# A change to a kernel

A Trainium2 kernel in raw Bass. Each change is traced through the code before it is run; then its result is given, and at the end why.

## The inputs

The reference program's inputs, by name, type and shape:

~~~text
L0_attn_hidden_states: float32 [4, 512, 256]
L0_attn_Wq: float32 [256, 256]
L0_attn_bq: float32 [256]
L0_attn_Wk: float32 [256, 64]
L0_attn_bk: float32 [64]
L0_attn_Wv: float32 [256, 64]
L0_attn_bv: float32 [64]
L0_attn_Wo: float32 [256, 256]
L0_attn_bo: float32 [256]
L0_ffn_ln_w: float32 [256]
L0_ffn_ff_ln_w: float32 [256]
L0_ffn_wq: float32 [256, 2048]
L0_ffn_wk: float32 [256, 512]
L0_ffn_wv: float32 [256, 512]
L0_ffn_wo: float32 [2048, 256]
L0_ffn_wg: float32 [256, 16]
L0_ffn_w1: float32 [16, 256, 256]
L0_ffn_w3: float32 [16, 256, 256]
L0_ffn_w2: float32 [16, 256, 256]
L1_attn_q_kernel: float32 [256, 2048]
L1_attn_k_kernel: float32 [256, 512]
L1_attn_v_kernel: float32 [256, 512]
L1_attn_out_kernel: float32 [2048, 256]
L1_ffn_in_gamma: float32 [256]
L1_ffn_in_beta: float32 [256]
L1_ffn_agg_w: float32 [256, 256]
L1_ffn_agg_b: float32 [256]
L1_ffn_pn_gamma: float32 [256]
L1_ffn_pn_beta: float32 [256]
L1_ffn_d1_w: float32 [256, 1024]
L1_ffn_d1_b: float32 [1024]
L1_ffn_d2_w: float32 [1024, 256]
L1_ffn_d2_b: float32 [256]
L1_ffn_bc_w: float32 [256, 256]
L1_ffn_bc_b: float32 [256]
L1_ffn_gate_w: float32 [256, 256]
L1_ffn_gate_b: float32 [256]
L1_ffn_out_gamma: float32 [256]
L1_ffn_out_beta: float32 [256]
~~~

## The kernel

This version passes the check below. Parts that the changes do not touch are left out, as marked.

~~~python
import itertools
import numpy as np
import concourse.bass as bass
from concourse import mybir
from contextlib import ExitStack
P = 128
B, S, D = 4, 512, 256
T = S // P
NT = B * T
KC = D // P
E, TOPK, H = 16, 4, 256
HC = H // P
# ... lines 13 to 18 left out
QW = 512
# ... lines 20 to 22 left out
KD = SKV * SD
# ... lines 24 to 30 left out
CAP = B * S
SPARE = E * CAP
BLOCKS = B * S * TOPK // P + E - 1
# ... lines 34 to 41 left out
class Count:
    def __init__(self, sem):
        self.sem, self.n = sem, 0
    def up(self, by=1):
        self.n += by
        return (self, self.n)
    def now(self):
        return (self, self.n)
class Gate:
    def __init__(self, eng):
        self.eng, self.met = eng, {}
    def wait_ge(self, *values):
        flat, most = list(values), {}
        while flat:
            v = flat.pop()
            if isinstance(v, list):
# ... lines 58 to 60 left out
        for count, value in most.items():
# ... lines 62 to 73 left out
        self.before, self.full, self.free = (bank.empty, bank.uses - 1), (bank.filled, bank.uses), (bank.empty, bank.uses)
# ... lines 75 to 85 left out
        self.ap, self.after, self.users = ap, after, []
# ... lines 87 to 95 left out
    def __init__(self, kind, of=None):
        self.kind, self.of = kind, of
# ... lines 98 to 103 left out
def cols(c0, n):
    return slice(c0, c0 + n)
class Plan:
    def __init__(self, nc, io, out, ctx):
        self.nc, self.io, self.out, self.ctx = nc, io, out, ctx
        self.order = []
        self.scalar_made, self.vector_made, self.pool_made = (self.count(n) for n in ("scalar_made", "vector_made", "pool_made"))
# ... lines 111 to 113 left out
        self.res = top("res", [P, NT, D])
        self.ident = top("ident", [P, P])
        self.half = top("minus_half", [P, NT])
# ... lines 117 to 119 left out
        self.first_sum = nc.dram_tensor("first_sum", (B * S + P, D), F32, kind="Internal").ap()
        self.second_sum = nc.dram_tensor("second_sum", (B * S + P, D), F32, kind="Internal").ap()
        self.res_saved = self.second_sum[0:B * S, :].rearrange("(t p) d -> t p d", p=P)
        self.sorted = nc.dram_tensor("sorted", (SPARE + P, ROW), F32, kind="Internal").ap()
        self.earlier, self.every = top("earlier", [P, P], BF16), top("every", [P, P], BF16)
# ... lines 125 to 131 stand in the diff
        self.res_ready = [None] * NT
        self.values_weighed = self.count("values_weighed")
    def count(self, name):
        return Count(self.ctx.enter_context(self.nc.semaphore(name)))
    def allocator(self, stack, prefix, side="left"):
        def sb(name, shape, dt=F32):
            return stack.enter_context(self.nc.sbuf_tensor(f"{prefix}_{name}", shape, dt, side=side))
        return sb
    def step(self, kind, of=None):
        s = Step(kind, of)
        self.order.append(s)
        return s
    def constants(self):
        s = self.step("constants")
        s.zeroed = self.pool_made.up()
        s.made = [self.pool_made.up() for _ in range(2)]
        self.constants_made = s.made[-1]
        s.filled = [self.pool_made.up() for _ in range(2)]
        s.earlier_made, s.rows_made, s.tokens_made = (self.pool_made.up() for _ in range(3))
# ... lines 151 to 154 left out
    def load(self, b):
        s = self.step("load")
        s.b, s.count = b, self.count(f"res_loaded{b}")
        self.res_ready[b * T:(b + 1) * T] = [s.count.up(16)] * T
    def fence(self):
        s = self.step("fence")
        s.after = [(b.empty, b.uses) for b in self.banks]
        s.after += [c.now() for c in (self.scalar_made, self.vector_made, self.pool_made)]
        self.boundary = s.after
        return s.after
    def fetch(self, pieces):
        s = self.step("fetch")
        i = self.stage.n % 2
        slot = self.stage.take()
        s.pieces = [(view(slot.ap[rows, :]), src) for rows, view, src in pieces]
        s.count, s.after = self.stage_loaded[i], slot.after
        slot.loaded = s.count.up(16 * len(pieces))
        return slot
    def split(self, slot, width, hi, lo, after=None, view=lambda a: a):
        s = self.step("split")
        s.raw, s.hi, s.lo, s.loaded, s.after = view(slot.ap[:, 0:width]), hi, lo, slot.loaded, after
        s.hi_made, s.lo_made = self.scalar_made.up(), self.pool_made.up()
        slot.users.append(s.lo_made)
        return s.lo_made
    def norm_buffers(self, sb, name, parts=P, tiles=T):
        n = Phase()
        n.p, n.n = parts, tiles
        n.st, n.mv = sb(name + "_st", [parts, tiles, 6]), sb(name + "_mv", [parts, tiles, 2])
        n.ve, n.rs = sb(name + "_ve", [parts, tiles]), sb(name + "_rs", [parts, tiles])
        n.read = []
        return n
    def statistics(self, norm, tiles, eps, ready):
        s = self.step("statistics")
        s.norm, s.tiles, s.eps, s.ready, s.after = norm, tiles, eps, ready, norm.read
        s.summed = [self.vector_made.up() for _ in tiles]
        s.aggregated = [self.vector_made.up() for _ in tiles]
        s.padded, s.rooted = self.vector_made.up(), self.pool_made.up()
        norm.read = [s.padded]
# ... lines 193 to 206 left out
    def attention(self, ph, wide, roomy, ahead):
        nc, io = self.nc, self.io
        stack = ExitStack()
        sb = self.allocator(stack, f"p{ph}", ("left", "right")[ph % 2])
        A = Phase()
        A.wide = wide
        A.hd = hd = 128 if wide else 64
        A.nk = nk = KW // hd
# ... lines 215 to 217 left out
        A.scale = 1.0 / float(np.sqrt(hd))
        def fetch_qkv(c):
            return self.fetch([(slice(0, P), into(0, QW, WQKV), chunks(wq[:, c * QW:(c + 1) * QW])),
                               (slice(0, P), into(QW, KW, WQKV), chunks(wk[:, c * KW:(c + 1) * KW])),
                               (slice(0, P), into(QW + KW, KW, WQKV), chunks(wv[:, c * KW:(c + 1) * KW]))])
        def fetch_o(c):
            rows = KV * hd
            return self.fetch([(slice(i * hd, (i + 1) * hd),
# ... lines 226 to 229 left out
        if not roomy:
            yield
        fence = self.boundary if roomy else self.fence()
        A.n_all = sb("n_tiles", [P, 4 * D])
# ... lines 234 to 236 left out
        A.w_hi, A.w_lo = (sb(f"w_{s}", [P, 2, KC * WQKV], F32R) for s in ("hi", "lo"))
        A.o_hi, A.o_lo = (sb(f"o_{s}", [P, 2, KV * D], F32R) for s in ("hi", "lo"))
        A.cs, A.sn = sb("cos", [P, T, hd]), sb("sin", [P, T, hd])
        A.lnw = sb("lnw", [P, KC])
        A.mask = sb("mask", [P, 2 * P if wide else S], BF16)
        if not wide:
            self.blank_rows(A, ph)
        s = self.step("attention_constants", A)
        s.after, s.count = fence, self.count(f"p{ph}_const")
        s.cos, s.sin = (io["rope1_cos"], io["rope1_sin"]) if wide else (io["rope0_cos"], io["rope0_sin"])
        s.norm_w = None if wide else io["L0_ffn_ln_w"]
        A.const = s.count.up(32 if wide else 48)
        s.zeroed, A.masked = self.pool_made.up(), self.pool_made.up()
        if wide:
            A.masked = self.pool_made.up()
# ... lines 252 to 258 left out
        if roomy:
            yield
            if ph:
                self.fence()
        A.aT_hi, A.aT_lo = (sb(f"aT_{s}", [P, B, KC, S], F32R) for s in ("hi", "lo"))
# ... lines 264 to 268 left out
        k_st = Ring([sb(f"k{i}", [P, 2, 2, S], F32R)[:, :, :, :] for i in range(2)])
        prob = Ring([sb(f"prob{i}", [P, S])[:, :] for i in range(8)])
# ... lines 271 to 274 left out
        A.r2 = sb("rms", [P, T])
# ... lines 276 to 282 left out
        def norm_batch(b):
            tiles = [b * T + t for t in range(T)]
            ready = [self.res_ready[i] for i in tiles]
            rooted = self.statistics(norm, [self.res[:, i, :] for i in tiles], LN_EPS, ready)
# ... lines 287 to 293 left out
            else:
                s.b, s.count, s.unread = b, self.count(f"p{ph}_saved{b}"), ph == 0
                s.saved = self.saved[b] = s.count.up(16)
                s.r2_read = r2_read[0]
                s.squared = [self.vector_made.up() for _ in range(3)]
                s.rms = self.pool_made.up()
                s.centred = [self.vector_made.up() for _ in tiles]
                s.made = [self.scalar_made.up() for _ in tiles]
                for i, u in zip(tiles, s.centred):
                    self.res_ready[i] = u
# ... lines 304 to 311 left out
        def prepare(c, b, unit):
            if c == 0:
                for _ in normed.pop(b):
# ... lines 315 to 323 left out
        def products_of(c, b, unit, t, rotated):
# ... lines 325 to 339 left out
            k.q_sum, k.k_sum = self.pool_made.up(), self.pool_made.up()
# ... lines 341 to 450 left out
        for n_u, (c, b) in enumerate(units):
# ... lines 452 to 476 left out
            for n_step, (t, g) in enumerate(steps):
                if c == 0 and b + 2 < B and n_step * 8 // len(steps) in (0, 2, 4, 6) and n_step % (len(steps) // 4) == 0:
                    next(normed[b + 2])
# ... lines 480 to 536 left out
        self.routing = itertools.chain(*routing)
        stack.close()
    def blank_rows(self, A, ph):
        s = self.step("blank", A)
        s.zeroed, A.blanked = self.pool_made.up(), self.vector_made.up()
        s.after = self.tables_made
        A.blank_count = self.count(f"p{ph}_blanked")
    def clear(self, A, e):
        s = self.step("clear", A)
        s.e, s.after = e, self.sorted_read
        self.sorted_clear = A.blank_count.up(16)
    def router(self, ph, rows, b, w_free, sorted_clear):
# ... lines 549 to 566 left out
        s.count, s.after, s.tables = self.count(f"p{ph}_lnw"), w_free, self.tables_made
# ... lines 568 to 572 left out
        R.saved = [self.count(f"p{ph}_summed{i}") for i in range(2)]
        R.sent = [self.count(f"p{ph}_sent{i}") for i in range(len(rows))]
        R.free = w_free
        R.n, R.read, R.all_saved, R.all_sent = 0, Phase(), [], []
        R.read.norm = R.read.small = None
        R.counted = R.started
        return R
    def route(self, R, tiles, ring, wait):
# ... lines 581 to 584 left out
        s.tiles, s.ready, s.after = tiles, [self.res_ready[i] for i in tiles], R.read.norm
        s.kept, s.keep_after = R.saved[R.n % 2], self.summed_read
# ... lines 587 to 589 left out
        for i in tiles:
            self.res_ready[i] = [self.res_ready[i], R.all_saved[-1]]
        yield
        s = self.step("route_mean", R)
        s.tiles, s.squared, s.slots = tiles, squared, slots
# ... lines 595 to 598 left out
        s.n, s.padded, s.after = n, padded, R.read.norm
        s.rooted = rooted = self.pool_made.up()
        yield
        s = self.step("route_scale", R)
        s.tiles, s.rooted, s.slots = tiles, rooted, slots
        R.read.norm = made = [self.vector_made.up() for _ in tiles][-1]
# ... lines 605 to 619 left out
        s.n, s.use, s.after = n, logits, R.read.small
# ... lines 621 to 637 left out
        R.counted, R.read.small = s.use.free, [s.placed, s.use.free]
# ... lines 639 to 651 left out
    def experts(self, ph, ahead):
        io = self.io
        stack = ExitStack()
        sb = self.allocator(stack, f"p{ph}", ("left", "right")[ph % 2])
        yield
# ... lines 657 to 662 stand in the diff
        A.day = sb("day", [P, 2])
        A.start = sb("start", [P, 2, E])
        A.iota = sb("iota", [P, 2 + 2 * E + TOPK * TOPK - 1], I32)
        h_in = Ring([sb(f"h_in{i}", [P, ROW])[:, :] for i in range(6)])
# ... lines 667 to 671 left out
        A.gate = sb("gate", [P, LATER])
        A.pick = sb("pick", [P, E])
        A.over = sb("over", [P, E, TOPK * TOPK - 1])
        A.cnt, A.ov, A.end, A.beg, A.lo, A.inn, A.w1 = (sb(n, [P, E]) for n in ("cnt", "ov", "end", "beg", "lo", "inn", "w1"))
        A.cum = sb("cum", [P, E, E])
        A.three, A.sums, A.list = sb("three", [P, 3, E]), sb("sums", [P, 3]), sb("list", [P, 2])
# ... lines 678 to 684 stand in the diff
        h_loaded = [self.count(f"p{ph}_h{i}") for i in range(6)]
        s = self.step("expert_tables", A)
        s.after = fence
        s.upto = [self.pool_made.up() for _ in range(2)]
        s.iotas = [self.pool_made.up() for _ in range(5)]
        A.tables = [self.vector_made.up() for _ in range(3)]
# ... lines 691 to 698 left out
        self.boundary = list(self.boundary) + R.all_sent
        block = {}
        def fetch_block(i):
# ... lines 702 to 706 left out
            o.loaded = s.count.up(16)
            s.list = A.rows_listed if i >= E else None
            self.sorted_read = o.loaded
# ... lines 710 to 731 left out
        def down_block(i):
# ... lines 733 to 738 left out
            s.count, s.before = A.add_count[i % 2], A.added[i % 2]
            A.added[i % 2] = s.count.up(16)
            o.y.users.append(A.added[i % 2])
            o.slot.users.append(A.added[i % 2])
        A.add_count, A.added = [self.count(f"p{ph}_add{i}") for i in range(2)], [list(R.all_saved), list(self.saved)]
# ... lines 744 to 759 left out
        for i in range(BLOCKS):
# ... lines 761 to 770 left out
            if i:
                down_block(i - 1)
            if i + 4 < BLOCKS:
                fetch_block(i + 4)
            if i + 2 < BLOCKS:
# ... lines 776 to 788 stand in the diff
        stack = ExitStack()
        sb = self.allocator(stack, f"p{ph}", ("left", "right")[ph % 2])
        A = Phase()
        PRE = "L0_attn_"
        WW = D + 2 * KD + D
        QK = D + KD
        A.w_hi, A.w_lo = (sb(f"w_{s}", [P, KC, WW], F32R) for s in ("hi", "lo"))
        A.b_raw, A.sign, A.fill = sb("b_raw", [2, QK]), sb("sign", [2, 1]), sb("fill", [2, S])
        A.b_hi, A.b_st, A.ones = sb("b_hi", [2, QK], F32R), sb("b_st", [2, QK], F32R), sb("ones", [2, S], F32R)
        A.bv, A.bo = sb("bv", [P, KD]), sb("bo", [P, D])
        def put(c0, n):
            return lambda a: a[:, 0:KC * WW].rearrange("p (c n) -> p c n", c=KC)[:, :, c0:c0 + n]
        slot = self.fetch([(slice(0, P), put(0, D), chunks(io[PRE + "Wq"])),
                           (slice(0, P), put(D, KD), chunks(io[PRE + "Wk"])),
                           (slice(0, P), put(D + KD, KD), chunks(io[PRE + "Wv"])),
                           (slice(0, P), put(D + 2 * KD, D), chunks(io[PRE + "Wo"]))])
        s = self.step("small_constants", A)
        s.after, s.count = self.boundary, self.count(f"p{ph}_const")
# ... lines 807 to 813 left out
        for to, x in (by_group(0, D), by_group(D, KD), (lambda a: a[..., QK:WW], lambda a: a[..., QK:WW])):
            w_ready.append(self.split(slot, KC * WW, to(A.w_hi[:, :, :]), to(A.w_lo[:, :, :]), view=lambda a, x=x: x(as_chunks(a))))
        s = self.step("small_bias", A)
        s.loaded = const
        s.parts = [(lambda a, f=to: f(a[:, :]), lambda a, f=x: f(a[:, :])) for to, x in (by_group(0, D), by_group(D, KD))]
        s.filled, _, s.signed = (self.pool_made.up() for _ in range(3))
        s.ones = self.scalar_made.up()
        s.rounded = [self.scalar_made.up() for _ in s.parts]
        ones, b_ready = s.ones, [s.ones] + [self.vector_made.up() for _ in s.parts]
        yield
        fence = self.fence()
        A.q_st = [sb(f"q_st{i}", [P, SKV, S], F32R) for i in range(2)]
        A.k_st = [sb(f"k_st{i}", [P, SKV, S], F32R) for i in range(2)]
        v_aug = Ring([sb(f"v_aug{i}", [P, T, SKV, VR])[:, :, :, :] for i in range(2)])
        s = self.step("small_ones", A)
        s.after, s.ones, s.count = fence, ones, self.count(f"p{ph}_ones")
        ones_there = s.count.up(16 * 2 * KV)
        uT_hi, uT_lo = (Ring([sb(f"uT_{s}{i}", [P, KC, S], F32R)[:, :, :] for i in range(1)]) for s in ("hi", "lo"))
        qp = Ring([sb(f"qp{i}", [P, 2, S], F32R)[:, :, :] for i in range(2)])
        qp_saved = [self.count(f"p{ph}_save{i}") for i in range(2)]
        A.nmax = sb("nmax", [P, 2, T, KV, 2])
        A.nm_hi = sb("nm_hi", [P, T, KV, 2], F32R)
        A.nm_two = sb("nm_two", [P, 2, T, KV, 2, 2])
        A.nm_p = [sb(f"nm_p{i}", [2 * 8, S], F32R) for i in range(2)]
        A.zero = sb("zero", [P, S], BF16)
        prT = Ring([sb(f"prT{i}", [P, S])[:, :] for i in range(12)])
        o_sb = Ring([sb(f"o_sb{i}", [P, S])[:, :] for i in range(2)])
        rsum = Ring([sb(f"rsum{i}", [P, T, KV])[:, :, :] for i in range(2)])
        o_tm = Ring([sb(f"o_tm{i}", [P, T, D])[:, :, :] for i in range(2)])
        oT_hi, oT_lo = (Ring([sb(f"oT_{s}{i}", [P, KC, S], F32R)[:, :, :] for i in range(1)]) for s in ("hi", "lo"))
# ... lines 844 to 847 left out
        stacked = [[self.count(f"p{ph}_qk{i}_{part}") for part in range(2)] for i in range(2)]
        nm_stored = [self.count(f"p{ph}_nm{i}") for i in range(2)]
        stack_ready, stack_read, v_aug_of, v_ready, o_tm_of, o_made, nm_done = {}, {}, {}, {}, {}, {}, {}
        nmax_read, nm_p_read, two_read = [None, None], [None, None], [None, None]
        def values_fill():
            s = self.step("small_fills", A)
            s.v_aug = [x.ap for x in v_aug.slots]
            s.v_zeroed, s.v_made = [], []
            for _ in range(2):
                s.v_zeroed.append(self.pool_made.up())
                s.v_made.append(self.pool_made.up())
            A.v_filled = s.v_made[-1]
            A.zeroed = self.pool_made.up()
        rooted, pace = {}, [None]
        def measure(b):
            tiles = [b * T + t for t in range(T)]
            rooted[b] = self.statistics(norms[b], [self.res[:, i, :] for i in tiles], LN_EPS, [self.res_ready[i] for i in tiles])
        def prelude(b, ring):
            slots, made = [], []
            for t in range(T):
                s = self.step("small_normed", A)
                s.norm, s.t, s.i, s.rooted, s.slot = norms[b], t, b * T + t, rooted[b], n_tile.take()
                s.ready = self.res_ready[s.i]
# ... lines 871 to 885 left out
            saved = []
            for c0, width, tile in ((D, KD, None), (0, P, 0), (P, P, 1)):
# ... lines 888 to 899 left out
                saved.append(f.count.up(32 if tile is None else 64))
                f.pp.users.append(saved[-1])
# ... lines 902 to 904 left out
            for part, groups in enumerate((slice(0, 2), slice(2, SKV))):
                for r in range(KV):
                    s = self.step("small_stack", A)
                    s.b, s.k_saved, s.saved, s.free, s.groups, s.count = b, saved[0], saved, stack_read.get(b - 2), groups, stacked[b % 2][part]
# ... lines 909 to 939 left out
        def peaks_of_all():
            store = None
            for b in range(B):
                for qt in range(4):
                    steps = maxima(b, qt)
                    if store:
                        for _ in range(4):
                            next(steps)
# ... lines 948 to 953 left out
        def tick():
            for item in list(later):
# ... lines 956 to 1004 left out
        def tail(b):
# ... lines 1006 to 1015 left out
            for t in range(T):
                s = self.step("small_out", A)
                s.t, s.i, s.use, s.oh, s.ol, s.ready = t, b * T + t, wring.take(), oh.ap, ol.ap, o_ready
                s.res_ready, s.const = self.res_ready[s.i], const
                self.res_ready[s.i] = self.pool_made.up()
                yield
                yield
# ... lines 1023 to 1033 stand in the diff
            next(peaks, None)
        for b in range(B):
            def beside():
                if b + 1 < B:
                    yield from prelude(b + 1, wring)
# ... lines 1039 to 1045 left out
            for qt in range(4):
                for n, _ in enumerate(attend(b, qt)):
                    next(peaks, None)
                    if n % 2:
                        next(side, None)
# ... lines 1051 to 1057 left out
    def thought(self, ph, final, roomy, ahead):
        io = self.io
        stack = ExitStack()
        sb = self.allocator(stack, f"p{ph}", ("left", "right")[ph % 2])
        A = Phase()
        PRE = "L1_ffn_"
        slot = self.fetch([(slice(0, P), lambda a: a[:, 0:KC * D].rearrange("p (c n) -> p c n", c=KC),
                            chunks(io[PRE + "gate_w"]))])
        if not roomy:
            yield
        fence = self.boundary if roomy else self.fence()
        A.gw_hi, A.gw_lo = (sb(f"gw_{s}", [P, KC * D], F32R) for s in ("hi", "lo"))
        A.agg, A.bc = sb("agg", [P, KC, D]), sb("bc", [P, KC, D])
        A.d1, A.d2 = sb("d1", [P, KC, HH]), sb("d2", [P, HN, D])
        A.d1b = sb("d1b", [P, HN])
        A.gb, A.og, A.ob = sb("gb", [P, D]), sb("og", [P, D]), sb("ob", [P, D])
        A.rows = {k: sb("r_" + k, [B, D]) for k in ("in_gamma", "in_beta", "agg_b", "pn_gamma", "pn_beta", "d2_b", "bc_b")}
        A.sel = sb("sel", [B, B, P])
        s = self.step("thought_constants", A)
        s.after, s.first, s.count = fence, self.count(f"p{ph}_first"), self.count(f"p{ph}_const")
        first, const = s.first.up(64), s.count.up(16 * 11)
        s.zeroed, A.sel_made = self.pool_made.up(), self.pool_made.up()
        if roomy:
# ... lines 1081 to 1083 left out
        A.u = sb("u", [P, NT, D])
        A.gt = sb("gate", [P, NT, D])
        uT_hi, uT_lo = (Ring([sb(f"uT_{s}{i}", [P, KC, S], F32R)[:, :, :] for i in range(2)]) for s in ("hi", "lo"))
        A.last = sb("last", [B, D])
        A.th, A.nrm = sb("thought", [B, D]), sb("nrm", [B, D])
        A.tT = sb("tT", [P, KC, B])
        A.hid, A.hid2 = sb("hid", [P, HN, B]), sb("hid2", [P, HN, B])
        A.bc4 = sb("bc4", [B, D])
        A.bcast = sb("bcast", [P, B, D])
        norm_last, norm, nrm4 = (self.norm_buffers(sb, "ll", tiles=B), self.norm_buffers(sb, "ln", tiles=T - 1),
                                 self.norm_buffers(sb, "l4", parts=B, tiles=1))
# ... lines 1095 to 1097 left out
        def layer_norm(stats, tiles):
            ready = [self.res_ready[i] for i in tiles]
            rooted = self.statistics(stats, [self.res[:, i, :] for i in tiles], LN_EPS, ready)
            s = self.step("thought_normed", A)
            s.norm, s.tiles, s.ready, s.rooted = stats, tiles, ready, rooted
            s.made = [self.vector_made.up() for _ in tiles]
# ... lines 1104 to 1115 stand in the diff
            tiles = [b * T + t for t in range(T)]
            ready, _ = yield from self.feature_major([A.u[:, i, :] for i in tiles], [u_ready[i] for i in tiles], wring,
                                                     hi.ap, lo.ap, after=[hi.after, lo.after])
            for t, i in enumerate(tiles):
                s = self.step("gate", A)
# ... lines 1121 to 1128 left out
            for i in tiles:
                self.res_ready[i] = self.pool_made.up()
# ... lines 1131 to 1135 left out
        def beside(n):
            for _ in range(n):
                next(back, None)
        def ln4(dst, src, ready, gamma, beta, loaded):
            rooted = self.statistics(nrm4, [src], FFN_EPS, [ready])
            s = self.step("thought_ln", A)
            s.norm, s.dst, s.src, s.gamma, s.beta, s.loaded, s.rooted = nrm4, dst, src, gamma, beta, loaded, rooted
# ... lines 1143 to 1146 left out
        read = {"tT": None, "hid": None, "hid2": None}
# ... lines 1148 to 1151 left out
        def linear(w, ready, loaded, bias, dst):
            s = self.step("thought_linear", A)
            s.w, s.ready, s.use, s.bias, s.dst = w, [ready, loaded], cring.take(), bias, dst
            read["tT"] = s.use.full
            return s.use.free
        if not roomy:
# ... lines 1158 to 1167 left out
        for step in range(4):
            n1 = ln4(A.nrm[:, :], A.th[:, :], thr, A.rows["pn_gamma"], A.rows["pn_beta"], const)
            s = self.step("thought_bias", A)
            s.ready = n1
# ... lines 1172 to 1177 stand in the diff
            s.gelu = read["hid"] = self.scalar_made.up()
            if step == 0:
                ahead()
            beside(BESIDE[1])
# ... lines 1182 to 1188 left out
        s.ready = [g_ready[i] for i in range(NT)]
        gated = [self.scalar_made.up() for _ in range(NT)]
# ... lines 1191 to 1196 left out
        out_count = self.count(f"p{ph}_out")
        weighted, out_rooted = {}, {}
        def weight(b):
            s = self.step("weight", A)
            s.b, s.ready = b, [gated[b * T + T - 1], b_ready[b]]
            for i in range(b * T, (b + 1) * T):
                weighted[i] = self.pool_made.up()
# ... lines 1204 to 1212 left out
        for b in range(B):
# ... lines 1214 to 1219 left out
            s.res_ready = [self.res_ready[i] for i in range(b * T, (b + 1) * T)]
            s.scaled = [self.vector_made.up() for _ in range(T)]
            s.made = [self.vector_made.up() for _ in range(T)]
            for t in range(T):
                self.res_ready[b * T + t] = s.made[t]
# ... lines 1225 to 1232 left out
    def whole(self):
        def ahead_of(ph):
            return lambda: next(runs[ph + 1]) if ph + 1 < len(runs) else None
# ... lines 1236 to 1241 left out
        self.boundary = []
        self.load(0)
        next(runs[0])
# ... lines 1245 to 1251 left out
def tensor_program(pe, plan):
# ... lines 1253 to 1256 left out
    for s in plan.order:
        A = s.of
# ... lines 1259 to 1266 left out
        elif s.kind in ("q_product", "q_rotate"):
# ... lines 1268 to 1288 left out
        elif s.kind == "scores":
# ... lines 1290 to 1294 left out
            for i, (qp, kp) in enumerate(((0, 0), (4, 0), (0, 1))):
                for h in s.heads:
                    rows = slice(0, P) if A.wide else cols(h.j % 2 * A.hd, A.hd)
# ... lines 1298 to 1456 left out
        elif s.kind == "block_turn":
            o = s.o
            w.wait_ge(o.turned.before, o.loaded)
# ... lines 1460 to 1488 left out
def scalar_program(act, plan):
    w = Gate(act)
    made = plan.scalar_made.sem
    for s in plan.order:
        A = s.of
        if s.kind == "fence":
            w.wait_ge(*s.after)
        elif s.kind == "split":
            w.wait_ge(s.loaded, s.after)
# ... lines 1498 to 1501 left out
        elif s.kind == "normed":
            for t, i in enumerate(s.tiles):
                w.wait_ge(s.centred[t], s.rms, s.slots[t].after)
                act.activation(s.slots[t].ap, plan.res[:, i, :], ACT.Copy, scale=A.r2[:, t:t + 1]).then_inc(made)
# ... lines 1506 to 1526 left out
        elif s.kind == "small_bias":
            w.wait_ge(s.loaded, s.filled)
# ... lines 1529 to 1560 left out
        elif s.kind == "route_square":
            for t, i in enumerate(s.tiles):
                w.wait_ge(s.ready[t], s.after, s.slots[t].after)
                act.activation(s.slots[t].ap[:, 0:D], plan.res[:, i, :], ACT.Square, accum_out=A.ms[:, t:t + 1]).then_inc(made)
# ... lines 1565 to 1585 left out
def vector_program(dve, plan):
    w = Gate(dve)
    made = plan.vector_made.sem
    res = plan.res
    for s in plan.order:
        A = s.of
        if s.kind == "fence":
            w.wait_ge(*s.after)
        elif s.kind == "statistics":
# ... lines 1595 to 1599 left out
            for i in range(n.n):
                w.wait_ge(s.summed[i])
                dve.bn_aggr(n.mv[:, i, :], n.st[:, i, :]).then_inc(made)
            w.wait_ge(s.aggregated[-1])
            dve.tensor_scalar(n.ve[:, :], n.mv[:, :, 1], s.eps, None, ALU.add).then_inc(made)
# ... lines 1605 to 1607 left out
        elif s.kind == "normed":
# ... lines 1609 to 1614 left out
            dve.tensor_scalar(n.ve[:, :], n.ve[:, :], RMS_EPS, None, ALU.add).then_inc(made)
            for t, i in enumerate(s.tiles):
                w.wait_ge(None if s.unread else s.saved, s.ready[t])
# ... lines 1618 to 1625 left out
        elif s.kind in ("q_rotate", "k_rotate"):
# ... lines 1627 to 1671 left out
        elif s.kind == "project_out":
            w.wait_ge(s.use.full, s.res_ready)
            dve.tensor_tensor(res[:, s.i, :], s.use.ap[:, 0:D], res[:, s.i, :], ALU.add).then_inc(s.use.free[0].sem)
# ... lines 1675 to 1679 left out
        elif s.kind == "small_bias":
            for made_hi, (out, x) in zip(s.rounded, s.parts):
                w.wait_ge(made_hi, s.signed, s.loaded)
                dve.scalar_tensor_tensor(out(A.b_st), out(A.b_hi).bitcast(F32), A.sign[:, 0:1], x(A.b_raw), ALU.mult, ALU.add).then_inc(made)
# ... lines 1684 to 1712 left out
        elif s.kind == "small_out":
            w.wait_ge(s.use.full, s.res_ready)
            dve.tensor_tensor(res[:, s.i, :], s.use.ap[:, 0:D], res[:, s.i, :], ALU.add).then_inc(s.use.free[0].sem)
        elif s.kind == "thought_normed":
            n = s.norm
            for t, i in enumerate(s.tiles):
                w.wait_ge(s.rooted, s.ready[t])
                dve.tensor_scalar(A.u[:, i, :], res[:, i, :], n.mv[:, t, 0:1], n.rs[:, t:t + 1],
                                  ALU.subtract, ALU.mult).then_inc(made)
        elif s.kind == "gate":
            w.wait_ge(s.use.full, s.const)
            dve.tensor_tensor(A.gt[:, s.i, :], s.use.ap[:, 0:D], A.gb[:, :], ALU.add).then_inc(s.use.free[0].sem)
        elif s.kind == "thought_ln":
            n = s.norm
            w.wait_ge(s.loaded, s.aggregated)
            dve.scalar_tensor_tensor(s.dst, s.src, n.mv[:, 0, 0:1], s.gamma[:, :], ALU.subtract, ALU.mult).then_inc(made)
            w.wait_ge(s.rooted, s.scaled)
            dve.scalar_tensor_tensor(s.dst, s.dst, n.rs[:, 0:1], s.beta[:, :], ALU.mult, ALU.add).then_inc(made)
        elif s.kind == "thought_linear":
            w.wait_ge(s.use.full)
            dve.tensor_tensor(s.dst[:, :], s.use.ap[0:B, 0:D], s.bias[:, :], ALU.add).then_inc(s.use.free[0].sem)
# ... lines 1734 to 1737 left out
        elif s.kind == "thought_bias":
            w.wait_ge(s.ready)
            dve.tensor_tensor(A.th[:, :], A.th[:, :], A.rows["d2_b"][:, :], ALU.add).then_inc(made)
        elif s.kind == "thought_up":
            w.wait_ge(s.use.full, s.hid_read)
            dve.tensor_tensor(A.hid[:, :, :], s.use.ap[:, 0:HN * B].rearrange("p (h b) -> p h b", h=HN),
                              A.d1b[:, :].unsqueeze(2).to_broadcast([P, HN, B]), ALU.add).then_inc(s.use.free[0].sem)
        elif s.kind == "thought_down":
            w.wait_ge(s.use.full, s.biased)
            dve.tensor_tensor(A.th[:, :], s.use.ap[0:B, 0:D], A.th[:, :], ALU.add).then_inc(s.use.free[0].sem)
        elif s.kind == "add_out":
            for n, i in enumerate(s.tiles):
                w.wait_ge(s.ready[n])
                dve.tensor_tensor(A.u[:, i, :], A.u[:, i, :], A.gt[:, i, :], ALU.add).then_inc(made)
        elif s.kind == "thought_out":
# ... lines 1753 to 1757 left out
            for t in range(T):
                i = s.b * T + t
                w.wait_ge(s.scaled[t], s.res_ready[t])
                dve.scalar_tensor_tensor(res[:, i, :], A.u[:, i, :], n.rs[:, t:t + 1], res[:, i, :],
                                         ALU.mult, ALU.add).then_inc(made)
# ... lines 1763 to 1765 left out
        elif s.kind == "blank":
            w.wait_ge(s.zeroed, s.after)
            dve.tensor_copy(A.blank[:, TOKEN:TOKEN + 1].bitcast(I32), plan.token[:, NT:NT + 1]).then_inc(made)
# ... lines 1769 to 1775 left out
        elif s.kind == "route_mean":
            n = len(s.tiles)
            w.wait_ge(s.squared[-1])
            dve.tensor_scalar(A.ms[:, 0:n], A.ms[:, 0:n], 1.0 / D, RMS_EPS, ALU.mult, ALU.add).then_inc(made)
# ... lines 1780 to 1782 left out
        elif s.kind == "route_scale":
            for t, i in enumerate(s.tiles):
                w.wait_ge(s.rooted, A.lnw_loaded)
                dve.scalar_tensor_tensor(s.slots[t].ap[:, 0:D], plan.res[:, i, :], A.rs[:, t:t + 1], A.lnw,
# ... lines 1787 to 1805 left out
        elif s.kind == "route_place":
            n = s.n
            w.wait_ge(s.use.full, s.counted, s.place.after)
            dve.tensor_tensor(A.pos[:, 0:n, :], s.use.ap[:, 0:n * E].rearrange("p (t e) -> p t e", t=n),
                              plan.next_row[:, :].unsqueeze(1).to_broadcast([P, n, E]), ALU.add).then_inc(made)
# ... lines 1811 to 1815 left out
            dve.tensor_reduce(A.gs[:, 0, 0:n], A.ex[:, 0:n, :], axis=AX.X, op=ALU.add).then_inc(made)
# ... lines 1817 to 1822 left out
            dve.tensor_scalar(s.place.ap[:, 0:n, :], A.most[:, 0:n, 0:TOPK], -1.0, None, ALU.add).then_inc(made)
# ... lines 1824 to 1826 left out
            dve.tensor_tensor(plan.next_row[:, :], plan.next_row[:, :], s.use.ap[:, 2 * E:3 * E], ALU.add).then_inc(s.use.free[0].sem)
# ... lines 1828 to 1832 left out
        elif s.kind == "list_counts":
            done = iter(s.steps)
            def step():
                t = next(done)
                return t
# ... lines 1838 to 1843 left out
            dve.tensor_reduce(A.ov[:, :], A.over[:, :, :], axis=AX.X, op=ALU.add).then_inc(made)
# ... lines 1845 to 1847 left out
            dve.tensor_reduce(A.end[:, :], A.cum[:, :, :], axis=AX.X, op=ALU.add).then_inc(made)
# ... lines 1849 to 1854 left out
            dve.scalar_tensor_tensor(A.w1[:, :], A.beg[:, :], float(-P), A.start[:, 0, :], ALU.mult, ALU.add).then_inc(made)
# ... lines 1856 to 1860 left out
            dve.tensor_reduce(A.sums[:, :], A.three[:, :, :], axis=AX.X, op=ALU.add).then_inc(made)
            w.wait_ge(step())
            dve.tensor_copy(A.list[:, 1:2], A.sums[:, 1:2]).then_inc(made)
            dve.scalar_tensor_tensor(A.list[:, 0:1], A.sums[:, 0:1], float(SPARE), A.sums[:, 2:3], ALU.add, ALU.add).then_inc(made)
# ... lines 1865 to 1879 left out
        elif s.kind == "block_down":
# ... lines 1881 to 1883 left out
            else:
                d = o.i - E
                w.wait_ge(o.loaded, o.gated)
                dve.tensor_tensor_reduce(A.pick[:, :], o.slot.ap[:, GATES:GATES + E], A.one[:, d, :], 1.0, 0.0,
                                         ALU.mult, ALU.add, A.gate[:, d:d + 1]).then_inc(made)
                gate = A.gate[:, d:d + 1]
            w.wait_ge(o.down.full, o.loaded, o.picked, o.y.after)
            if o.i % 2:
# ... lines 1892 to 1901 stand in the diff
    made = plan.pool_made.sem
    own = Own(plan.pool_made)
    for s in plan.order:
        A = s.of
        if s.kind == "fence":
            w.wait_ge(*s.after)
        elif s.kind == "constants":
# ... lines 1909 to 1926 left out
            pool.iota(plan.token[:, :], [[P, NT + 1]], 0, 1).then_inc(made)
# ... lines 1928 to 1952 left out
        elif s.kind == "k_rotate":
# ... lines 1954 to 1956 left out
            pool.tensor_tensor(s.tm.ap[:, 0:QW], s.ra.ap[:, 0:QW], s.rb.ap[:, 0:QW], ALU.add).then_inc(made)
            to = s.tm.ap[:, QW:QW + nk * P].rearrange("p (g r d) -> p g r d", g=nk, r=nk)
# ... lines 1959 to 1962 left out
            pool.tensor_tensor(to, a, b, ALU.add).then_inc(made)
# ... lines 1964 to 1985 left out
        elif s.kind == "small_out":
            w.wait_ge(s.use.free, s.const)
            w.wait_ge(own.turn())
            pool.tensor_tensor(plan.res[:, s.i, :], plan.res[:, s.i, :], A.bo[:, :], ALU.add).then_inc(made)
# ... lines 1990 to 1996 left out
        elif s.kind == "gate_bias":
            w.wait_ge(*s.ready)
            for i in s.tiles:
                w.wait_ge(own.turn())
                pool.tensor_tensor(plan.res[:, i, :], plan.res[:, i, :], A.ob[:, :], ALU.add).then_inc(made)
# ... lines 2002 to 2033 left out
        elif s.kind == "block_down":
            o = s.o
            w.wait_ge(o.down.free, s.before)
            to = plan.second_sum if o.i % 2 else plan.first_sum
            pool.indirect_dma_start(to[:, :], bass.IndirectOffsetOnAxis(o.slot.ap[:, TOKEN:TOKEN + 1].bitcast(U32), 0),
                                    o.y.ap, None, compute_op=ALU.add).then_inc(s.count.sem, 16)
def sync_program(sp, plan):
    w = Gate(sp)
    io, res = plan.io, plan.res
    x_tiles = io["L0_attn_hidden_states"].rearrange("b (t p) d -> (b t) p d", p=P)
    for s in plan.order:
        A = s.of
        if s.kind == "load":
            tiles = slice(s.b * T, s.b * T + T)
            sp.dma_start(res[:, tiles, :], x_tiles[tiles].rearrange("t p d -> p t d")).then_inc(s.count.sem, 16)
# ... lines 2049 to 2059 left out
        elif s.kind == "normed":
            tiles = slice(s.b * T, (s.b + 1) * T)
            if s.unread:
                sp.dma_start(plan.res_saved[tiles], x_tiles[tiles]).then_inc(s.count.sem, 16)
            else:
                w.wait_ge(*s.ready)
                sp.dma_start(plan.res_saved[tiles].rearrange("t p d -> p t d"), res[:, tiles, :]).then_inc(s.count.sem, 16)
# ... lines 2067 to 2073 left out
        elif s.kind == "small_ones":
            w.wait_ge(*s.after, s.ones)
            for m in A.k_st:
                for r in range(KV):
                    sp.dma_start(m[r * RT + ROWS:r * RT + ROWS + 2, :, :].bitcast(F32),
                                 A.ones[:, :].bitcast(F32).unsqueeze(1).to_broadcast([2, SKV, S])).then_inc(s.count.sem, 16)
        elif s.kind == "small_parts":
            w.wait_ge(s.hi_made, s.use.free, s.after)
            if s.tile is None:
                to = plan.k_saved[s.b % 2]
                sp.dma_start(to[0:2].rearrange("m p n -> p m n"),
                             s.pp.ap[0:KD, 0, :].bitcast(F32).unsqueeze(1).to_broadcast([KD, 2, S])).then_inc(s.count.sem, 16)
                sp.dma_start(to[2], s.pp.ap[0:KD, 1, :].bitcast(F32)).then_inc(s.count.sem, 16)
            else:
                for i in range(2):
                    to, rows = plan.q_saved[s.b % 2, 2 * s.tile + i], cols(i * KD, KD)
                    sp.dma_start(to[0:PARTS:2].rearrange("m p n -> p m n"),
                                 s.pp.ap[rows, 0, :].bitcast(F32).unsqueeze(1).to_broadcast([KD, 2, S])).then_inc(s.count.sem, 16)
                    sp.dma_start(to[1], s.pp.ap[rows, 1, :].bitcast(F32)).then_inc(s.count.sem, 16)
        elif s.kind == "small_stack":
# ... lines 2094 to 2098 left out
            w.wait_ge(*s.saved)
# ... lines 2100 to 2118 left out
        elif s.kind == "thought_last":
            w.wait_ge(s.ready)
            sp.dma_start(A.last[:, :], A.u[P - 1:P, T - 1:NT:T, :]).then_inc(s.count.sem, 16)
        elif s.kind == "thought_out" and s.final:
            tiles = slice(s.b * T, (s.b + 1) * T)
            w.wait_ge(s.made[-1])
            sp.dma_start(plan.out[s.b].rearrange("(t p) d -> p t d", p=P), res[:, tiles, :]).then_inc(s.count.sem, 16)
# ... lines 2126 to 2129 left out
        elif s.kind == "clear":
            rows = slice(s.e * CAP, (s.e + 1) * CAP) if s.e < E else slice(SPARE, SPARE + P)
            to = plan.sorted[rows, :].rearrange("(j p) n -> p j n", p=P)
            w.wait_ge(A.blanked, s.after)
            sp.dma_start(to, A.blank[:, :].unsqueeze(1).to_broadcast([P, CAP // P if s.e < E else 1, ROW])).then_inc(A.blank_count.sem, 16)
# ... lines 2135 to 2137 left out
        elif s.kind == "route_square":
            t0, n = s.tiles[0], len(s.tiles)
            w.wait_ge(*s.ready, s.keep_after)
            sp.dma_start(plan.first_sum[t0 * P:(t0 + n) * P, :].rearrange("(t p) d -> p t d", p=P),
                         res[:, t0:t0 + n, :]).then_inc(s.kept.sem, 16)
# ... lines 2143 to 2149 left out
        elif s.kind == "block_load":
            o = s.o
            w.wait_ge(s.after, o.slot.after)
            if o.i < E:
                at = o.i * CAP
            else:
                w.wait_ge(s.list)
# ... lines 2157 to 2168 stand in the diff
    plan.whole()
    with nc.Block() as block:
        block.sync(lambda sp: sync_program(sp, plan))
        block.gpsimd(lambda pool: pool_program(pool, plan))
        block.vector(lambda dve: vector_program(dve, plan))
# ... lines 2174 to 2176 left out
def _rope_tables():
    f = np.float32
    pos = np.arange(S, dtype=f)[:, None]
# ... lines 2180 to 2190 left out
def kernel(**inputs):
# ... lines 2192 to 2195 left out
    for name, value in {**inputs, **_rope_tables()}.items():
        a = np.ascontiguousarray(value)
        arrays[f"in_{name}"] = a
        io[name] = nc.dram_tensor(f"in_{name}", a.shape, mybir.dt.from_np(a.dtype), kind="ExternalInput").ap()
    out = nc.dram_tensor("out", (B, S, D), mybir.dt.float32, kind="ExternalOutput").ap()
# ... lines 2201 to 2203 left out
~~~

## The check

Each version is built for the chip and then run in the instruction-level simulator with its race detector on. The run must end, and the outputs must be finite and agree with the reference within bounds. A version can fail by a data race, a semaphore race, a deadlock, NaN or inf, wrong values, a read of memory that it has not written, or a refusal by the build. The simulator fills memory that was never written with NaN and refuses most reads of bytes that still belong to an earlier tile.

## Change 1, to the kernel above

~~~diff
--- before.py
+++ after.py
@@ -125,7 +125,7 @@
         self.first_row, self.next_row = top("first_row", [P, E]), top("next_row", [P, E])
         self.token, self.row_ids = top("token", [P, NT + 1], I32), top("row_ids", [P, E], I32)
         self.wg = top("wg", [P, KC, E])
-        self.sorted_read = self.summed_read = None
+        self.sorted_read = self.summed_read = self.sums = None
         self.q_saved = nc.dram_tensor("q_saved", (2, KV, PARTS, KD, S), F32, kind="Internal").ap()
         self.k_saved = nc.dram_tensor("k_saved", (2, PARTS, KD, S), F32, kind="Internal").ap()
         self.saved = [None] * B
@@ -657,6 +657,7 @@
         A = Phase()
         R = self.routed
         fence = self.fence()
+        A.xin = sb("xin", [P, NT, D])
         A.w = sb("w", [P, E, EW])
         A.jump = sb("jump", [P, TOPK * TOPK - 1])
         A.upto = sb("upto", [P, E, E])
@@ -678,7 +679,6 @@
         A.li = sb("li", [1, 2 * P], I32)
         A.which = sb("which", [P, LATER + 1, E], BF16)
         A.one = sb("one", [P, LATER + 1, E])
-        A.xin = sb("xin", [P, NT, D])
         upring, turnring, yring = Banks(self.banks[0:2]), Banks(self.banks[2:6]), Banks(self.banks[6:8])
         A.w_count = [self.count(f"p{ph}_w{e}") for e in range(E)]
         w_ready = [c.up(48) for c in A.w_count]
@@ -776,13 +776,20 @@
                 turn_block(i + 2)
         aturn_block(BLOCKS - 1)
         down_block(BLOCKS - 1)
-        for b in range(B):
-            s = self.step("expert_sum", A)
-            s.b, s.count, s.added = b, self.count(f"p{ph}_sum{b}"), list(A.added)
-            s.res_ready = [self.res_ready[b * T + t] for t in range(T)]
-            s.loaded = self.summed_read = s.count.up(32)
-            for t in range(T):
-                self.res_ready[b * T + t] = self.vector_made.up()
+        parts = itertools.count()
+        def sums(tiles):
+            s = self.step("sum_read", A)
+            s.tiles, s.count, s.added = tiles, self.count(f"p{ph}_sum{next(parts)}"), list(A.added)
+            numbers = range(NT)[tiles]
+            s.res_ready = [self.res_ready[i] for i in numbers]
+            loaded = self.summed_read = s.count.up(32)
+            def add():
+                s = self.step("sum_add", A)
+                s.numbers, s.loaded = numbers, loaded
+                for i in numbers:
+                    self.res_ready[i] = self.vector_made.up()
+            return add
+        self.sums = sums
         stack.close()
     def small_attention(self, ph, ahead):
         io = self.io
@@ -1023,11 +1030,14 @@
             oh.users.append(s.use.full)
             ol.users.append(s.use.full)
         LEAD = 48
+        adds = [self.sums(slice(b * T, (b + 1) * T)) for b in range(B)]
+        values_fill()
+        adds[0]()
         measure(0)
-        values_fill()
         for _ in prelude(0, first_ring):
             pass
         for b in range(1, B):
+            adds[b]()
             measure(b)
         peaks = peaks_of_all()
         for _ in range(LEAD):
@@ -1104,12 +1114,22 @@
             for i, m in zip(tiles, s.made):
                 u_ready[i] = m
             stats.read = [s.made[-1]]
-        ends = [b * T + T - 1 for b in range(B)]
+        ends, adds = [b * T + T - 1 for b in range(B)], {}
+        if roomy:
+            of_ends, adds[0] = self.sums(slice(T - 1, NT, T)), self.sums(slice(0, T - 1))
+            of_ends()
         layer_norm(norm_last, ends)
         s = self.step("thought_last", A)
         s.ready, s.count = u_ready[ends[-1]], self.count(f"p{ph}_last")
         last_loaded = s.count.up(16)
+        if roomy:
+            for b in range(1, B):
+                adds[b] = self.sums(slice(b * T, b * T + T - 1))
+        def add_up(b):
+            if b in adds:
+                adds.pop(b)()
         def gates(b):
+            add_up(b)
             layer_norm(norm, [b * T + t for t in range(T - 1)])
             yield
             hi, lo = uT_hi.take(), uT_lo.take()
@@ -1172,6 +1192,10 @@
             s.made = thr = self.vector_made.up()
             beside(BESIDE[0])
             c1 = columns(A.nrm, n1)
+            if step == 0:
+                for b in range(B):
+                    add_up(b)
+                self.boundary = list(self.boundary) + [self.vector_made.now()]
             s = self.step("thought_up", A)
             s.ready, s.use, s.hid_read, s.hid2_read = [c1, const], cring.take(), read["hid"], read["hid2"]
             read["tT"] = s.use.full
@@ -1892,10 +1916,9 @@
                 dve.tensor_scalar(o.y.ap, o.down.ap[:, 0:D], gate, 0.5, ALU.mult, ALU.mult).then_inc(o.down.free[0].sem)
             else:
                 dve.tensor_scalar(o.y.ap, o.down.ap[:, 0:D], gate, None, ALU.mult).then_inc(o.down.free[0].sem)
-        elif s.kind == "expert_sum":
+        elif s.kind == "sum_add":
             w.wait_ge(s.loaded)
-            for t in range(T):
-                i = s.b * T + t
+            for i in s.numbers:
                 dve.scalar_tensor_tensor(res[:, i, :], res[:, i, :], 0.5, A.xin[:, i, :], ALU.mult, ALU.add).then_inc(made)
 def pool_program(pool, plan):
     w = Gate(pool)
@@ -2157,12 +2180,11 @@
                 d = o.i - E
                 at = sp.value_load(A.li[0:1, d:d + 1], min_val=0, max_val=SPARE)
             sp.dma_start(o.slot.ap, plan.sorted[bass.ds(at, P), :]).then_inc(s.count.sem, 16)
-        elif s.kind == "expert_sum":
-            tiles = slice(s.b * T, (s.b + 1) * T)
+        elif s.kind == "sum_read":
             w.wait_ge(*s.added, *s.res_ready)
-            sp.dma_start(res[:, tiles, :], plan.first_sum[s.b * T * P:(s.b + 1) * T * P, :].rearrange("(t p) d -> p t d", p=P)
-                         ).then_inc(s.count.sem, 16)
-            sp.dma_start(A.xin[:, tiles, :], plan.res_saved[tiles].rearrange("t p d -> p t d")).then_inc(s.count.sem, 16)
+            for to, summed in ((res, plan.first_sum), (A.xin, plan.second_sum)):
+                sp.dma_start(to[:, s.tiles, :], summed[0:B * S, :].rearrange("(t p) d -> p t d", p=P)[:, s.tiles, :]
+                             ).then_inc(s.count.sem, 16)
 def build(nc, io, out):
     ctx = ExitStack()
     plan = Plan(nc, io, out, ctx)
~~~

### Trace

1. The diff, in order.
 - `self.sums = None` is added.
 - `A.xin` `[P, NT, D]` moves from last to first allocation of the experts stack.
 - The `expert_sum` steps leave `experts`. A closure `sums(tiles)` replaces them: `sum_read` (SP, count +32), then a returned `add` that makes `sum_add` (DVE).
 - `small_attention` calls four `sums`, then `values_fill()` (now before `measure(0)`), then the adds.
 - `thought`, when roomy, sums tiles 3, 7, 11, 15 first, then three tiles per batch. `gates` calls `add_up(b)`.
 - At `step == 0`, all remaining adds are made and `self.boundary` gains `vector_made.now()`.
 - The DVE branch iterates `s.numbers`. The SP branch issues two DMAs, from `first_sum` and `second_sum`.

2. Values and indices. `res_saved` is `second_sum[0:B * S, :].rearrange("(t p) d -> t p d", p=P)`. The new source is the same tensor as `p t d`, indexed by tile, so the bytes are the same. `slice(b*4, b*4+4)` gives 0..3, 4..7, up to 12..15. `slice(T-1, NT, T)` gives 3, 7, 11, 15, and `slice(b*4, b*4+3)` gives the rest; together they cover 16 tiles once. The formula 0.5*res + xin is unchanged. Values close.

3. Semaphores. Each part has its own count, numbered by `next(parts)`: 4 for small, 5 for roomy thought. Two DMAs of 16 make 32, and every wait is for 32. No wait can be met by a partial value. For each tile, `self.res_ready[i] = self.vector_made.up()` runs in the order of the DVE instructions. In `thought`, `of_ends()` comes before the two `layer_norm` steps that use it. Closed.

4. Does `add_up` lose or repeat an add? `adds.pop(b)()` runs once per key. `gates(b)` may run it first. At step 0 the loop takes all that remain, before `ahead()`. If the loop runs it first, `gates` later skips it and reads the new `res_ready`. Closed.

5. Lifetime of `xin` against phase ph+2, which allocates on the same side. In `thought`, `ahead()` follows the adds, and the boundary includes `vector_made.now()`, so the constants that SP loads for the next phase wait for the DVE reads. In `small_attention` the boundary is the fence made before the adds. The next phase's SP loads come later in SP order. SP meanwhile waits in `small_parts` and `small_stack` on results that depend on normalised tiles, and the DVE queue puts all four adds ahead of the peak work. The call of `ahead` stands in lines left out, but an order through those waits is plausible. No fault printed here.

6. `xin` against the next phase on the opposite side. The stacks grow toward each other, and `xin` is 16*256*4 = 16384 bytes at the outer edge. The small stack's total cannot be formed exactly, because several widths and 844 to 847 are left out. The move to first place is the protective line. This remains a risk.

7. What went with the removed block? Formerly DVE did `w.wait_ge(s.loaded)` on the sums, SP had waited `*s.added` before issuing them, and the adds raised `vector_made`. The next phase's fence takes `c.now() for c in (scalar_made, vector_made, pool_made)`, so it stood behind the completion of the last indirect DMAs. Now `sums` is called after that fence.

8. What the fence still covers. `s.after` holds bank empties and the three engine counts. The accumulating DMAs of the final `down_block(78)` and `down_block(77)` raise only `A.add_count[0]` and `A.add_count[1]`: `.then_inc(s.count.sem, 16)`. They read `o.y.ap` and the offsets in `o.slot.ap[:, TOKEN:TOKEN + 1]`. With 6 `h_in` slots, 78 uses slot 0 and 77 uses slot 5. Nothing in the printed fence names these counts. `self.boundary + R.all_sent` covers router sends only. Pool's fence orders Pool instructions but not the DMA completions; the Trainium skill, in its page on DMA, says only the full completion semaphore shows the end of a transfer.

9. Which writes of the small phase run between the fence and `sum_read`? In plan order `small_ones` comes first: SP does `w.wait_ge(*s.after, s.ones)`, then writes `m[r * RT + ROWS:r * RT + ROWS + 2, :, :]` for both `k_st` buffers. `values_fill` then writes `v_aug` and `zero` from Pool. Neither waits for `added`. The `q_st` writes by `small_stack` come after `sum_read` on SP, whose wait blocks the queue, so they are ordered.

10. Do the bytes overlap? Outer experts offsets, assuming three D by H weights per expert (EW = 1536): xin 16384 + w 98304 + about 1.4 KiB of small tables puts `h_in` near 116 KB, for about 6.7 KB, with the other rings, among them probably y, after it. The small stack with SKV = 8, SD = 8 (inferred from the row stacking) has about 19.5 KB of constants, q_st 2*16384, then k_st from roughly 52 KB to 85 KB. With about 31 KB of top tensors under the roughly 208 KiB usable, `h_in` lies about 59 to 66 KB from the small edge, inside `k_st`, and the rings after it straddle its start. The `ones` rows fall in partitions that y and the slots also occupy. These sizes rest partly on left-out constants, so the overlap is likely, not proved.

11. Would another wait close it? `down_block` waits `s.before`, the DMA two blocks earlier, so 75 and 76 are complete but 77 and 78 are not. `o.y.users` matters only to a later take of that ring, and none follows. In `thought` the early new writers depend on the sums, so the exposure is mainly in the small phase.

12. Weighing. Values, counts and add order hold. The riskiest place is the lost completion of the last two accumulating DMAs before memory is reused. It would show as an unordered DMA read against the `k_st` or fill write, on every schedule where the addresses overlap. A pass would need the layout to keep those bytes apart. The forecast leans to a data race.

Verdict before the run: it fails with a data race (chance of passing: 42 in 100).

### Result

The version read memory that it had not written, or went out of bounds.

~~~text
RuntimeError: Attempt to read data for sbuf tensor p1_h_in0 (id: 82) accessed memory that's potentially conflicting with
  - p2_k_st0 (line 138, 
~~~

## Trying a fix

Steps 7 to 10 found this. The message's `p1_h_in0` is slot 0, read for offsets by block 78's accumulating DMA, and `p2_k_st0` holds the `ones` rows; the message is cut there. The fence must also carry the last `A.added` values, which covers every engine that waits on it.

~~~diff
--- before.py
+++ after.py
@@ -127,4 +127,5 @@
         self.wg = top("wg", [P, KC, E])
         self.sorted_read = self.summed_read = self.sums = None
+        self.adds_landed = []
         self.q_saved = nc.dram_tensor("q_saved", (2, KV, PARTS, KD, S), F32, kind="Internal").ap()
         self.k_saved = nc.dram_tensor("k_saved", (2, PARTS, KD, S), F32, kind="Internal").ap()
@@ -161,4 +162,5 @@
         s.after = [(b.empty, b.uses) for b in self.banks]
         s.after += [c.now() for c in (self.scalar_made, self.vector_made, self.pool_made)]
+        s.after += self.adds_landed
         self.boundary = s.after
         return s.after
@@ -791,4 +793,5 @@
             return add
         self.sums = sums
+        self.adds_landed = list(A.added)
         stack.close()
     def small_attention(self, ph, ahead):
~~~

`small_ones` on SP and the fills behind Pool's fence now start only after both add counts are full, so the offsets and `y` are read before reuse. The fence of a roomy `thought` gains the same wait. Pool issues both DMAs before it reaches the fence, so no cycle arises. The remaining risk is `p1_xin` meeting a deep small-phase stack, or an early constant of a later phase written over it; either could have been hidden until now. Chance of passing: 77 in 100.

The patched version passed the check.

The run passes with both add counts in the fence, which bears out the lost wait; it does not show which read the message meant, and the patched version was not run on a chip. The patch cures the fault. It gives up running the `ones` writes and fills beside the last two adds; the deferred sums stay. The forecast's wait at a roomy `thought` guesses at left-out lines: the printed one is `fence = self.boundary if roomy else self.fence()`.

## Why change 1 failed

The deciding rule, that only the full completion increment shows a DMA has finished, is the Trainium skill's, in its page on DMA. In the passing kernel `expert_sum` stood before the fence: SP did `w.wait_ge(*s.added, *s.res_ready)`, DVE waited `s.loaded`, and the fence took the later `vector_made`. A chip is exposed too: offsets may be overwritten before they are used. Not run there.

The trace in hindsight. Steps 7 to 9 reached the cause. Step 12 went wrong in the kind of failure: "would show as an unordered DMA read", so a data race. It did not weigh that a read of `h_in` that comes after the write of `k_st`, a different tensor over the same bytes, is refused. `stack.close()` followed by `A.k_st = [sb(` shows the closed stack and the new one, and the check states that most reads of bytes that still belong to an earlier tile are refused.

Step 5 asks another question, whether the reads of `xin` end before the phase after next writes on the same side, and the runs do not contradict it: the patched version still makes the small phase's adds after the fence, and it passes. Step 10's `SKV` = 8, `SD` = 8, `EW` = 1536 and its offsets are guesses; the message, not that sum, establishes the overlap. The 42 in 100 for passing was too high for a lost wait already traced to both ends.

To carry over. When a step that waits on DMA completions moves past a fence, check that the fence, or another wait ahead of the new writes, still stands behind those DMA counts before another stack reuses the bytes. If the old and new tiles are different tensors, also consider the refusal of a read of another tile's bytes, besides a race.
